# A change to a kernel

A Trainium2 kernel in Tile. Each change is traced through the code before it is run; then its result is given, and at the end why.

## The inputs

From the reference program:

~~~python
kernel_name = 'mk_gps_d2_gnn_r16_1be55d'
~~~

The reference program's inputs, by name, type and shape:

~~~text
x: float32 [625, 768]
src: int32 [10000]
dst: int32 [10000]
edge_type_8: int32 [10000]
L0_gnn_W1: float32 [8, 768, 768]
L0_gnn_root1: float32 [768, 768]
L0_gnn_b1: float32 [768]
L0_gnn_W2: float32 [8, 768, 768]
L0_gnn_root2: float32 [768, 768]
L0_gnn_b2: float32 [768]
L0_mix_W_qkv: float32 [768, 2304]
L0_mix_b_qkv: float32 [2304]
L0_mix_W_proj: float32 [768, 768]
L0_mix_b_proj: float32 [768]
L0_mix_random_features: float32 [256, 64]
L0_ffn_Wg: float32 [768, 8]
L0_ffn_bg: float32 [8]
L0_ffn_W1: float32 [8, 768, 192]
L0_ffn_b1: float32 [8, 192]
L0_ffn_W2: float32 [8, 192, 384]
L0_ffn_b2: float32 [8, 384]
L0_ffn_W3: float32 [8, 384, 768]
L0_ffn_b3: float32 [8, 768]
L1_gnn_W1: float32 [768, 1024]
L1_gnn_a_src1: float32 [4, 256]
L1_gnn_a_dst1: float32 [4, 256]
L1_gnn_b1: float32 [1024]
L1_gnn_g1: float32 [1024]
L1_gnn_be1: float32 [1024]
L1_gnn_Wr1: float32 [768, 1024]
L1_gnn_br1: float32 [1024]
L1_gnn_W2: float32 [1024, 768]
L1_gnn_a_src2: float32 [1, 768]
L1_gnn_a_dst2: float32 [1, 768]
L1_gnn_b2: float32 [768]
L1_gnn_g2: float32 [768]
L1_gnn_be2: float32 [768]
L1_gnn_Wr2: float32 [1024, 768]
L1_gnn_br2: float32 [768]
L1_mix_w_qkv: float32 [768, 2304]
L1_mix_w_proj: float32 [768, 768]
L1_mix_ln_in_g: float32 [768]
L1_mix_ln_in_b: float32 [768]
L1_mix_ln_out_g: float32 [768]
L1_mix_ln_out_b: float32 [768]
L1_ffn_router_w: float32 [768, 8]
L1_ffn_router_b: float32 [8]
L1_ffn_w1: float32 [8, 768, 1152]
L1_ffn_b1: float32 [8, 1152]
L1_ffn_w2: float32 [8, 1152, 768]
L1_ffn_b2: float32 [8, 768]
~~~

## The kernel

This version passes the check below. Parts that the changes do not touch are left out, as marked.

~~~python
from contextlib import ExitStack
import concourse.bass as bass
import concourse.tile as tile
from concourse import mybir
from concourse._compat import with_exitstack
F32 = mybir.dt.float32
BF16 = mybir.dt.bfloat16
I32 = mybir.dt.int32
AF = mybir.ActivationFunctionType
OP = mybir.AluOpType
AX = mybir.AxisListType
PSUM = bass.MemoryType.PSUM
DRAM = bass.MemoryType.DRAM
N = 625
T = 125
# ... lines 16 to 21 stand in the diff
EC = E // T
NR = 8
DQ = 5
SROW = NR * DQ * 128
TRASH = 628 * NR * DQ
TROWS = 25600
NEG = -1.0e30
NS = 17
SPARE = 625
LN_EPS = 1e-5
@with_exitstack
def kernel_body(ctx: ExitStack, tc: tile.TileContext, a: dict, out: bass.AP):
# ... lines 34 to 45 stand in the diff
    lane = const.tile([128, 128], F32, name="lane")
    nc.gpsimd.iota(lane, pattern=[[1, 128]], base=0, channel_multiplier=0,
                   allow_small_or_imprecise_dtypes=True)
    trash = const.tile([128, 1], F32, name="trash")
    nc.gpsimd.iota(trash, pattern=[[0, 1]], base=TRASH, channel_multiplier=1,
                   allow_small_or_imprecise_dtypes=True)
    spare = const.tile([128, 1], F32, name="spare")
# ... lines 53 to 62 stand in the diff
    nc.vector.tensor_scalar(upper_bf, jp, 0.0, None, op0=OP.is_gt)
    ones_bf = const.tile([128, 128], BF16, name="ones_bf")
# ... lines 65 to 70 stand in the diff
    nc.gpsimd.iota(steps, pattern=[[0, 8], [128, NB]], base=0, channel_multiplier=0,
                   allow_small_or_imprecise_dtypes=True)
    token = const.tile([128, NB], F32, name="token")
    nc.gpsimd.iota(token, pattern=[[T, NB]], base=-SPARE, channel_multiplier=1, allow_small_or_imprecise_dtypes=True)
    def ps_tile():
        return psum.tile([128, 2, 512], F32, name="ps")
    def slots(ps, rows, n=NB):
        return ps.rearrange("p a c -> p (a c)")[:rows].rearrange("p (b c) -> p b c", c=128)[:, :n, :T]
    def halves(t):
        return t.rearrange("p (a n) -> p a n", a=2)
    def blk(b):
        return slice(b * T, (b + 1) * T)
    def row(name, n, off=0):
        t = rowp.tile([128, 1024], F32, name="row")
        v = a[name]
        nc.sync.dma_start(t[:, :n], bass.AP(tensor=v.tensor, offset=v.offset + off, ap=[[0, 128], [1, n]]))
        return t[:, :n]
    def columns(name, rows, width):
        t = rowp.tile([128, 1024], F32, name="row")
        v = a[name]
        nc.sync.dma_start(t[:rows, :width], bass.AP(tensor=v.tensor, offset=v.offset, ap=[[width, rows], [1, width]]))
        ps = ps_tile()
        nc.tensor.transpose(ps[:width, 0, :rows], t[:rows, :width], ident[:rows, :rows])
        c = const.tile([width, rows], F32, name=f"cols_{name}")
        nc.vector.tensor_copy(c, ps[:width, 0, :rows])
        return c
    def slabs(w, cols, per, pool=None, bufs=None):
        v = w.rearrange("(k p) o -> p k o", p=128)
        nk = v.shape[1]
        tiles = []
        for k0 in range(0, nk, per):
            n = min(per, nk - k0)
            t = (pool or wpool).tile([128, 2304], F32, name="w", bufs=bufs)
            tv = t[:, : n * cols].rearrange("p (k o) -> p k o", k=n)
            nc.sync.dma_start(tv, v[:, k0 : k0 + n, :])
            tiles.append(tv)
        return lambda k: tiles[k // per][:, k % per, :]
    def evac(dst, src, i):
        if i % 2:
            nc.vector.tensor_copy(dst, src)
        else:
            nc.scalar.copy(dst, src)
    def to_columns(src, dst, nk):
        nc.vector.memset(dst[:, :, N:NP], 0.0)
        for k in range(nk):
            ps = ps_tile()
            s = slots(ps, 128)
# ... lines 118 to 123 stand in the diff
            for k in range(nk):
                nc.tensor.matmul(ps[:T, h, :width], xT[:, k, blk(b)], w_of(k)[:, h * width : (h + 1) * width],
                                 start=(k == 0), stop=(k == nk - 1))
        return ps[:T, :, :width]
    def column_matmul(xT, w_of, nk, c0, width=128):
        ps = ps_tile()
        for h in range(2):
            for k in range(nk):
# ... lines 132 to 157 stand in the diff
        for b in range(NB):
            nc.vector.tensor_mul(t[:, b, :], t[:, b, :], g[:T])
            nc.vector.tensor_add(t[:, b, :], t[:, b, :], be[:T])
    def top2(s):
        mine = s[:, :, :, None].to_broadcast([T, NB, 8, 8])
        other = s[:, :, None, :].to_broadcast([T, NB, 8, 8])
        gt = small.tile([T, NB, 8, 8], F32, name="tk_gt", bufs=1)
        eq = small.tile([T, NB, 8, 8], F32, name="tk_eq", bufs=1)
        nc.vector.tensor_tensor(gt, other, mine, op=OP.is_gt)
        nc.vector.tensor_tensor(eq, other, mine, op=OP.is_equal)
        nc.vector.tensor_mul(eq, eq, earlier[:T, None, :, :].to_broadcast([T, NB, 8, 8]))
        nc.vector.tensor_add(gt, gt, eq)
        sel = small.tile([T, NB, 8], F32, name="tk_sel")
        nc.vector.tensor_reduce(sel, gt, AX.X, OP.add)
        nc.vector.tensor_scalar(sel, sel, 1.5, None, op0=OP.is_lt)
        return sel
    def exp_shifted(s):
        m = small.tile([T, NB], F32, name="sm_m")
        nc.vector.tensor_reduce(m, s, AX.X, OP.max)
        e = small.tile([T, NB, 8], F32, name="sm_e")
        nc.vector.tensor_sub(e, s, m[:, :, None].to_broadcast([T, NB, 8]))
        nc.scalar.activation(e, e, AF.Exp)
        return e
    def normalised(e):
        s = small.tile([T, NB], F32, name="sm_s")
        nc.vector.tensor_reduce(s, e, AX.X, OP.add)
        nc.vector.reciprocal(s, s)
        p = small.tile([T, NB, 8], F32, name="sm_p")
        nc.vector.tensor_mul(p, e, s[:, :, None].to_broadcast([T, NB, 8]))
        return p
    def router(tT, wname, bname):
        wg = small.tile([128, KC, 8], F32, name="wg")
        nc.sync.dma_start(wg, a[wname].rearrange("(k p) e -> p k e", p=128))
        bg = row(bname, 8)
        ps = ps_tile()
        for b in range(NB):
            for k in range(KC):
                nc.tensor.matmul(ps[:T, 0, b * 8 : (b + 1) * 8], tT[:, k, blk(b)], wg[:, k, :],
                                 start=(k == 0), stop=(k == KC - 1))
        s = small.tile([T, NB, 8], F32, name="scores")
# ... lines 198 to 204 stand in the diff
            nc.tensor.transpose(s[:, b, :], gates[:, b, :], ident[:T, :T])
        gT = small.tile([8, NB, T], F32, name="gT", bufs=1)
        nc.scalar.copy(gT, s)
        b3 = rowp.tile([128, 1024], F32, name="row")
        nc.sync.dma_start(b3[:8, :D], a[bname])
        for b in range(NB):
            ps = ps_tile()
            for h in range(2):
                nc.tensor.matmul(ps[:T, h, :384], gT[:, b, :], b3[:8, h * 384 : (h + 1) * 384], start=True, stop=True)
            nc.vector.tensor_add(halves(x[:, b, :]), ps[:T, :, :384], halves(x[:, b, :]))
    def token_rows(dram_ap, tile_ap, store):
        for p in (slice(0, 112), slice(112, T)):
# ... lines 217 to 220 left out
    def by_token(d):
        return d[0 : N, :].rearrange("(b p) d -> p b d", p=T)
    def dispatch(pool, keep, sel, gates):
# ... lines 224 to 226 left out
        ps = ps_tile()
        rk = ps[:, 0, : (NB + 1) * 8]
        nc.tensor.matmul(rk, upper_bf[:T, :], selb.rearrange("p b e -> p (b e)"), start=True, stop=False)
        for b in range(NB):
            n = NB - b
            nc.tensor.matmul(rk[:, (b + 1) * 8 :].rearrange("p (b e) -> p b e", e=8), ones_bf[:T, :],
                             selb[:, b : b + 1, :].to_broadcast([T, n, 8]), start=False, stop=(b == NB - 1))
# ... lines 234 to 236 left out
        nc.vector.tensor_tensor(over, rank[:, NB, :, None].to_broadcast([128, 8, NB]), steps, op=OP.is_gt)
        nblk = pool.tile([128, 8], F32, name="d_nblk", bufs=1)
        nc.vector.tensor_reduce(nblk, over, AX.X, OP.add)
        pre = pool.tile([128, 8, 8], F32, name="d_pre", bufs=1)
        nc.vector.tensor_mul(pre, nblk[:, None, :].to_broadcast([128, 8, 8]), earlier)
        first = pool.tile([128, 8], F32, name="d_first", bufs=1)
        nc.vector.tensor_reduce(first, pre, AX.X, OP.add)
        last = pool.tile([128, 8], F32, name="d_last", bufs=1)
        nc.vector.tensor_add(last, first, nblk)
        es8 = pool.tile([128, NS, 8], F32, name="d_es8", bufs=1)
        nc.vector.tensor_tensor(es8, last[:, None, :].to_broadcast([128, NS, 8]),
                                slot_no[:, :, None].to_broadcast([128, NS, 8]), op=OP.is_le)
# ... lines 249 to 260 left out
        two = pool.tile([T, 2, NB], F32, name="d_two", bufs=1)
# ... lines 262 to 264 left out
        later = pool.tile([T, NB, 8], F32, name="d_later", bufs=1)
# ... lines 266 to 281 left out
        nc.vector.tensor_tensor(lane_hot, lane[:T, None, :].to_broadcast([T, 2 * NB, 128]),
                                part[:, 0, :, None].to_broadcast([T, 2 * NB, 128]), op=OP.is_equal)
        slot_hot = pool.tile([T, 2 * NB, NS], F32, name="d_slot", bufs=1)
        nc.vector.tensor_tensor(slot_hot, slot_no[:T, None, :].to_broadcast([T, 2 * NB, NS]),
                                part[:, 1, :, None].to_broadcast([T, 2 * NB, NS]), op=OP.is_equal)
        put = pool.tile([T, 2, 2 * NB, NS], F32, name="d_put", bufs=1)
        for i in range(2):
            nc.vector.tensor_mul(put[:, i], slot_hot,
                                 val[:, i].rearrange("p c b -> p (c b)")[:, :, None].to_broadcast([T, 2 * NB, NS]))
        ps = ps_tile()
# ... lines 292 to 294 left out
        idx = keep.tile([128, NS], I32, name="d_idx", bufs=1)
        nc.vector.tensor_scalar(idx, ps[:, 0, :NS], spare, None, op0=OP.add)
        gate = keep.tile([128, NS], F32, name="d_gate", bufs=1)
        nc.vector.tensor_copy(gate, ps[:, 0, NS : 2 * NS])
        return idx, gate, es_i, es_hot
    def expert_biases(pool, keep, es_hot, table, n, name):
        p = table.shape[0]
        prod = pool.tile([p, NS, n, 8], F32, name=f"{name}_prod", bufs=1)
        nc.vector.tensor_mul(prod, table.rearrange("p e c -> p c e")[:, None, :, :].to_broadcast([p, NS, n, 8]),
                             es_hot[:p, :, None, :].to_broadcast([p, NS, n, 8]))
        out_ = keep.tile([p, NS, n], F32, name=name, bufs=1)
        nc.vector.tensor_reduce(out_, prod, AX.X, OP.add)
        return out_
    def expert(w, ex):
        return w[bass.ds(ex, 1), :, :].rearrange("a r c -> (a r) c")
    def gather(dst, table_d, rows):
        nc.gpsimd.indirect_dma_start(out=dst, out_offset=None, in_=table_d,
                                     in_offset=bass.IndirectOffsetOnAxis(ap=rows, axis=0))
    def scatter_add(table_d, src, rows):
        nc.gpsimd.indirect_dma_start(out=table_d, out_offset=bass.IndirectOffsetOnAxis(ap=rows, axis=0),
                                     in_=src, in_offset=None, compute_op=OP.add)
    def to_slot_columns(src, n):
        ps = ps_tile()
        sl = ps.rearrange("p a c -> p (a c)")[:, : n * 128].rearrange("p (k c) -> p k c", c=128)
        for k in range(n):
            nc.tensor.transpose(sl[:, k, :], src[:, k * 128 : (k + 1) * 128], ident)
        return sl
    earlier = const.tile([128, 8, 8], F32, name="earlier")
    nc.gpsimd.iota(earlier, pattern=[[-1, 8], [1, 8]], base=0, channel_multiplier=0,
                   allow_small_or_imprecise_dtypes=True)
    nc.vector.tensor_scalar(earlier, earlier, 0.0, None, op0=OP.is_lt)
    bqk = columns("L0_mix_b_qkv", 12, 128)
# ... lines 327 to 364 stand in the diff
            nc.vector.tensor_single_scalar(lo_i, dst_i, 127, op=OP.bitwise_and)
            src_f = edges.tile([T, EC], F32, name="src_f")
            rel_f = edges.tile([T, EC], F32, name="rel_f")
            hi_f = edges.tile([T, EC], F32, name="hi_f")
# ... lines 369 to 379 stand in the diff
                for j in range(G):
                    nc.tensor.transpose(pk[:, j, :], key[:, g * G + j : g * G + j + 1].to_broadcast([T, T]),
                                        ident[:T, :T])
                same = ebat.tile([T, G, T], BF16, name="same")
                nc.vector.tensor_tensor(same, pk, key[:, c, None].to_broadcast([T, G, T]), op=OP.is_equal)
# ... lines 385 to 390 stand in the diff
                nc.vector.tensor_reduce(first, prior, AX.X, OP.add)
                nc.vector.tensor_scalar(first, first, 0.0, None, op0=OP.is_equal)
                rowf = ebat.tile([T, G], F32, name="rowf")
                nc.vector.tensor_scalar(rowf, key[:, c], trash[:T], None, op0=OP.subtract)
                nc.vector.tensor_mul(rowf, rowf, first)
                idx = vals.tile([T, G], I32, name="idx")
                nc.vector.tensor_scalar(idx, rowf, trash[:T], None, op0=OP.add)
                ps = ps_tile()
# ... lines 399 to 410 stand in the diff
            nc.sync.dma_start(rf[:, :, 64:], rfv)
            rfT = mix.tile([128, 256], F32, name="rfT", bufs=1)
            ps = ps_tile()
            for c in range(2):
# ... lines 415 to 426 stand in the diff
                qT = mix.tile([128, NP], F32, name="qT")
                kT = mix.tile([128, NP], F32, name="kT")
                nc.scalar.activation(halves(qT), column_matmul(xnT, wq, KC, hp * 128), AF.Identity,
# ... lines 430 to 435 stand in the diff
                    rows = slice(64 * j, 64 * j + 64)
                    phi_q = mix.tile([128, 2, NP], F32, name="phi_q")
                    phis.append(phi_q)
                    for c in range(2):
                        ps = ps_tile()
                        for h in range(2):
                            nc.tensor.matmul(ps[:, h, :NH], rfT[rows, c * 128 : (c + 1) * 128],
                                             qT[rows, h * NH : (h + 1) * NH], start=True, stop=True)
                        nc.scalar.activation(halves(phi_q[:, c, :]), ps[:, :, :NH], AF.Relu, scale=0.125)
                    phi_k = mix.tile([T, NB, 256], F32, name="phi_k")
                    for b0, n in ((0, 4), (4, 1)):
                        ps = ps_tile()
                        pf = ps.rearrange("p a c -> p (a c)")[:T].rearrange("p (b m) -> p b m", m=256)
                        for b in range(b0, b0 + n):
                            nc.tensor.matmul(pf[:, b - b0, :], kT[rows, blk(b)], rfT[rows, :], start=True, stop=True)
                        nc.vector.tensor_scalar(phi_k[:, b0 : b0 + n, :], pf[:, :n, :], 0.125, 0.0,
                                                op0=OP.mult, op1=OP.max)
# ... lines 453 to 457 left out
                                             v[:, b, head * 64 : (head + 1) * 64],
                                             start=(b == 0), stop=(b == NB - 1))
                kv = mix.tile([128, 4, 64], F32, name="kv")
                nc.vector.tensor_scalar(kv, pkv[:, 0, :256].rearrange("p (c d) -> p c d", c=4), 1.0 / 256.0, None,
                                        op0=OP.mult)
                ps = ps_tile()
                for j in range(2):
                    for h in range(2):
                        for c in range(2):
# ... lines 467 to 480 stand in the diff
                    ps = token_matmul(srcT, w_of, KC, b)
                    if into:
                        nc.vector.tensor_add(halves(acc[:, b, :]), ps, halves(acc[:, b, :]))
                        nc.vector.tensor_add(acc[:, b, :], acc[:, b, :], brow[:T])
# ... lines 485 to 527 stand in the diff
    with tc.tile_pool(name="moe0", bufs=2) as moe:
        t = moe.tile([T, NB, D], F32, name="t", bufs=1)
        layernorm(x, t, D)
        tT = moe.tile([128, KC, NP], F32, name="tT", bufs=1)
        to_columns(t, tT, KC)
        s = router(tT, "L0_ffn_Wg", "L0_ffn_bg")
        sel = top2(s)
# ... lines 535 to 547 stand in the diff
                for j in range(NB):
# ... lines 549 to 555 stand in the diff
            idx, gate, es_i, es_hot = dispatch(moe, moe, sel, gates)
            c1 = expert_biases(moe, moe, es_hot, fb1.rearrange("p (e c) -> p e c", e=8), 2, "c1")
            c2 = expert_biases(moe, moe, es_hot, fb2.rearrange("p (e c) -> p e c", e=8), 3, "c2")
            for b in range(NS):
                ex = nc.sync.value_load(es_i[0:1, b : b + 1], min_val=0, max_val=7)
                w12 = wpool.tile([128, 2304], F32, name="w")
                w1 = w12[:, :1152].rearrange("p (k o) -> p k o", k=KC)
                w2 = w12[:96, 1152:1920].rearrange("p (k o) -> p k o", k=2)
                nc.sync.dma_start(w1, expert(a["L0_ffn_W1"], ex).rearrange("(k p) o -> p k o", p=128))
# ... lines 565 to 569 left out
                gather(xg, tokens_d[0], idx[:, b : b + 1])
                xT = moe.tile([128, KC, 128], F32, name="xT", bufs=3)
                evac(xT, to_slot_columns(xg, KC), b)
                ps = ps_tile()
# ... lines 574 to 578 left out
                for c in range(2):
                    nc.tensor.transpose(ps[:96, 1, c * 128 : (c + 1) * 128], a1[:, c * 96 : (c + 1) * 96], ident)
                for c in range(2):
                    nc.scalar.activation(h1[:, c, :], ps[:96, 1, c * 128 : (c + 1) * 128], AF.Gelu, bias=c1[:, b, c : c + 1])
                ps = ps_tile()
# ... lines 584 to 588 left out
                for c in range(3):
                    nc.tensor.transpose(ps[:, 1, c * 128 : (c + 1) * 128], a2[:, c * 128 : (c + 1) * 128], ident)
# ... lines 591 to 593 left out
                ps = ps_tile()
# ... lines 595 to 601 left out
    with tc.tile_pool(name="lay1", bufs=1) as lay:
        xnT = lay.tile([128, KC, NP], F32, name="xnT1")
        with tc.tile_pool(name="big1", bufs=3) as big, tc.tile_pool(name="mix1", bufs=1) as mix:
            def big_nat1():
                return big.tile([128, NB * D], F32, name="big")[:T, :].rearrange("p (b d) -> p b d", b=NB)
            def big_col1():
                return big.tile([128, NB * D], F32, name="big")[:, : KC * NP].rearrange("p (k n) -> p k n", k=KC)
            xn = big_nat1()
# ... lines 610 to 618 left out
            def unit_rows(c0):
                t = big_nat1()
                w_of = slabs(wqkv[:, c0 : c0 + D], D, 3)
# ... lines 622 to 631 left out
            w_of = slabs(wqkv[:, 2 * D : 3 * D], D, 3)
# ... lines 633 to 650 left out
            w_of = slabs(a["L1_mix_w_proj"], D, 3)
            for b in range(NB):
                nc.vector.tensor_add(halves(x[:, b, :]), token_matmul(qT, w_of, KC, b), halves(x[:, b, :]))
        with tc.tile_pool(name="wide", bufs=3) as wide, tc.tile_pool(name="gat", bufs=2) as gat:
# ... lines 655 to 657 left out
            def attend(xl, heads, srcname, dstname, bname, dst):
                width = xl.shape[2]
# ... lines 660 to 669 left out
                for h in range(heads):
                    ps = ps_tile()
                    sl = slots(ps, T)
# ... lines 673 to 688 left out
                for b in range(NB):
                    po = ps_tile()
                    pof = po.rearrange("p a c -> p (a c)")[:T]
                    for h in range(heads):
# ... lines 693 to 701 left out
                        sl = slots(ps, T)
# ... lines 703 to 723 left out
            w_of = slabs(a["L1_gnn_W1"], 1024, 2)
            for b in range(NB):
                evac(halves(xl[:, b, :]), token_matmul(xnT, w_of, KC, b, 512), b)
            g1 = wide_nat(1024)
            attend(xl, 4, "L1_gnn_a_src1", "L1_gnn_a_dst1", "L1_gnn_b1", g1)
            layernorm(g1, g1, 1024)
            affine(g1, "L1_gnn_g1", "L1_gnn_be1", 1024)
            w_of = slabs(a["L1_gnn_Wr1"], 1024, 2)
            br = row("L1_gnn_br1", 1024)
            for b in range(NB):
                ps = token_matmul(xnT, w_of, KC, b, 512)
                nc.vector.scalar_tensor_tensor(halves(g1[:, b, :]), halves(g1[:, b, :]), 0.0, ps, op0=OP.max, op1=OP.add)
                nc.vector.tensor_add(g1[:, b, :], g1[:, b, :], br[:T])
            gT = wide.tile([128, 5120], F32, name="wide")[:, : 8 * NP].rearrange("p (k n) -> p k n", k=8)
            to_columns(g1, gT, 8)
            w_of = slabs(a["L1_gnn_Wr2"], D, 3)
            br = row("L1_gnn_br2", D)
            for b in range(NB):
                nc.vector.tensor_add(halves(x[:, b, :]), token_matmul(gT, w_of, 8, b), halves(x[:, b, :]))
                nc.vector.tensor_add(x[:, b, :], x[:, b, :], br[:T])
            xl = wide_nat(D)
            w_of = slabs(a["L1_gnn_W2"], D, 3)
            for b in range(NB):
                evac(halves(xl[:, b, :]), token_matmul(gT, w_of, 8, b), b)
            g2 = wide_nat(D)
            attend(xl, 1, "L1_gnn_a_src2", "L1_gnn_a_dst2", "L1_gnn_b2", g2)
            layernorm(g2, g2, D)
# ... lines 751 to 753 left out
    later.close()
    with tc.tile_pool(name="keep1", bufs=1) as keep:
        with tc.tile_pool(name="route1", bufs=1) as route:
            t = route.tile([T, NB, D], F32, name="t")
            layernorm(x, t, D)
            tT = route.tile([128, KC, NP], F32, name="tT")
            to_columns(t, tT, KC)
            token_rows(by_token(tokens_d[1]), t, True)
            s = router(tT, "L1_ffn_router_w", "L1_ffn_router_b")
            probs = normalised(exp_shifted(s))
            sel = top2(probs)
            gates = small.tile([T, NB, 8], F32, name="gates1")
# ... lines 766 to 772 stand in the diff
                ex = nc.sync.value_load(es_i[0:1, b : b + 1], min_val=0, max_val=7)
                w1_of = slabs(expert(a["L1_ffn_w1"], ex), 1152, 2, moe, 6)
                w2_of = slabs(expert(a["L1_ffn_w2"], ex), D, 3)
                xg = moe.tile([128, D], F32, name="xg")
                gather(xg, tokens_d[1], idx[:, b : b + 1])
                xT = moe.tile([128, KC, 128], F32, name="xT")
                evac(xT, to_slot_columns(xg, KC), b)
                hT = moe.tile([128, 9, 128], F32, name="hT")
                for q in range(3):
                    ps = ps_tile()
# ... lines 783 to 787 left out
                    for c in range(3):
                        nc.tensor.transpose(ps[:, 1, c * 128 : (c + 1) * 128], a1[:, c * 128 : (c + 1) * 128], ident)
# ... lines 790 to 793 left out
                ps = ps_tile()
# ... lines 795 to 798 left out
                nc.vector.tensor_scalar(halves(y), ps[:, :, :384], gate[:, b : b + 1], None, op0=OP.mult)
                scatter_add(sums_d[1], y, idx[:, b : b + 1])
        nc.sync.dma_start(out[0:624, :].rearrange("(p r) d -> p (r d)", p=48),
                          sums_d[1][0:624, :].rearrange("(p r) d -> p (r d)", p=48))
        nc.sync.dma_start(out[624:N, :], sums_d[1][624:N, :])
_INS = [
    "x", "src", "dst", "edge_type_8",
    "L0_gnn_W1", "L0_gnn_root1", "L0_gnn_b1", "L0_gnn_W2", "L0_gnn_root2", "L0_gnn_b2",
    "L0_mix_W_qkv", "L0_mix_b_qkv", "L0_mix_W_proj", "L0_mix_b_proj", "L0_mix_random_features",
    "L0_ffn_Wg", "L0_ffn_bg", "L0_ffn_W1", "L0_ffn_b1", "L0_ffn_W2", "L0_ffn_b2", "L0_ffn_W3", "L0_ffn_b3",
# ... lines 809 to 812 left out
    "L1_ffn_router_w", "L1_ffn_router_b", "L1_ffn_w1", "L1_ffn_b1", "L1_ffn_w2", "L1_ffn_b2",
# ... lines 814 to 831 left out
~~~

## The check

Each version is built for the chip and then run in the instruction-level simulator with its race detector on. The run must end, and the outputs must be finite and agree with the reference within bounds. A version can fail by a data race, a semaphore race, a deadlock, NaN or inf, wrong values, a read of memory that it has not written, or a refusal by the build. The simulator fills memory that was never written with NaN and refuses most reads of bytes that still belong to an earlier tile. Tile gives a tile its slot at its first write; tiles of one tag take their slots in the order in which the code first writes them, while other ready work may be reordered; a deadlock over slots is found when the kernel is built. The race detector takes semaphore waits and drains, with what follows from them, as order. Queue order serves between TensorE's matmuls and transposes, except in the row-tile case below; on another engine it does not order a compute instruction's write after an earlier compute instruction's read, whatever the distance. It also counts as data races, when nothing orders them, two engines on one PSUM bank and 32-partition quadrant, reads included; two matmuls from different row tiles of one tiling mode into one bank and quadrant; and two Pool instructions in which different Q7 cores both read or both write the same 16 partitions, the cores being counted from each operand's start partition. A wait on an engine's compute instruction covers its earlier compute instructions. Most reads of SBUF or PSUM bytes last written under another tensor's name are refused, padding included.

## Change 1, to the kernel above

~~~diff
--- before.py
+++ after.py
@@ -16,6 +16,7 @@
 NB = 5
 NH = 313
 NP = 2 * NH
+HC = 314
 D = 768
 KC = D // 128
 E = 10000
@@ -34,12 +35,19 @@
     nc = tc.nc
     const = ctx.enter_context(tc.tile_pool(name="const", bufs=1))
     wpool = ctx.enter_context(tc.tile_pool(name="wpool", bufs=5))
-    rowp = ctx.enter_context(tc.tile_pool(name="rowp", bufs=4))
+    rowp = ctx.enter_context(tc.tile_pool(name="rowp", bufs=3))
     small = ctx.enter_context(tc.tile_pool(name="small", bufs=2))
     psum = ctx.enter_context(tc.tile_pool(name="psum", bufs=4, space=PSUM))
     dram = ctx.enter_context(tc.tile_pool(name="dram", bufs=1, space=DRAM))
-    x = const.tile([T, NB, D], F32, name="x")
-    nc.sync.dma_start(x, a["x"].rearrange("(b p) d -> p b d", p=T))
+    xpool = ctx.enter_context(tc.tile_pool(name="xpool", bufs=1))
+    def tokens_tile():
+        return xpool.tile([T, NB, D], F32, name="x")
+    def load_x(t):
+        for b in range(NB):
+            for p in (slice(0, 112), slice(112, T)):
+                nc.sync.dma_start(t[p, b, :], a["x"][b * T : (b + 1) * T, :][p])
+    x_in = tokens_tile()
+    load_x(x_in)
     jp = const.tile([128, 128], F32, name="jp")
     nc.gpsimd.iota(jp, pattern=[[1, 128]], base=0, channel_multiplier=-1,
                    allow_small_or_imprecise_dtypes=True)
@@ -53,10 +61,8 @@
     nc.gpsimd.iota(spare, pattern=[[0, 1]], base=SPARE, channel_multiplier=1, allow_small_or_imprecise_dtypes=True)
     ident = const.tile([128, 128], F32, name="ident")
     nc.vector.tensor_scalar(ident, jp, 0.0, None, op0=OP.is_equal)
-    lower = const.tile([128, 128], F32, name="lower")
-    nc.vector.tensor_scalar(lower, jp, 0.0, None, op0=OP.is_lt)
     lower_bf = const.tile([128, 128], BF16, name="lower_bf")
-    nc.vector.tensor_copy(lower_bf, lower)
+    nc.vector.tensor_scalar(lower_bf, jp, 0.0, None, op0=OP.is_lt)
     ones = const.tile([128, 128], F32, name="ones")
     nc.vector.memset(ones, 1.0)
     upper_bf = const.tile([128, 128], BF16, name="upper_bf")
@@ -65,6 +71,8 @@
     nc.vector.memset(ones_bf, 1.0)
     slot_no = const.tile([128, NS], F32, name="slot_no")
     nc.gpsimd.iota(slot_no, pattern=[[1, NS]], base=0, channel_multiplier=0, allow_small_or_imprecise_dtypes=True)
+    digit_no = const.tile([128, NR * DQ], F32, name="digit_no")
+    nc.gpsimd.iota(digit_no, pattern=[[1, NR * DQ]], base=0, channel_multiplier=0, allow_small_or_imprecise_dtypes=True)
     expert_no = const.tile([128, 8], F32, name="expert_no")
     nc.gpsimd.iota(expert_no, pattern=[[1, 8]], base=0, channel_multiplier=0, allow_small_or_imprecise_dtypes=True)
     steps = const.tile([128, 8, NB], F32, name="steps")
@@ -118,6 +126,12 @@
             for b in range(NB):
                 nc.tensor.transpose(s[:, b, :], src[:, b, k * 128 : (k + 1) * 128], ident[:T, :T])
             evac(dst[:, k, :N].rearrange("p (b c) -> p b c", c=T), s, k)
+    def block_to_columns(src, dst, nk, b):
+        ps = ps_tile()
+        s = slots(ps, 128, nk)
+        for k in range(nk):
+            nc.tensor.transpose(s[:, k, :], src[:, b, k * 128 : (k + 1) * 128], ident[:T, :T])
+        evac(dst[:, :, blk(b)], s, b)
     def token_matmul(xT, w_of, nk, b, width=384):
         ps = ps_tile()
         for h in range(2):
@@ -132,26 +146,27 @@
                 nc.tensor.matmul(ps[:width, h, :NH], w_of(k)[:, c0 : c0 + width], xT[:, k, h * NH : (h + 1) * NH],
                                  start=(k == 0), stop=(k == nk - 1))
         return ps[:width, :, :NH]
-    def layernorm(src, dst, width):
+    def layernorm(src, dst, width, blocks=range(NB)):
         half = width // 2
-        st = small.tile([T, NB, 2, 6], F32, name="ln_st")
-        mv = small.tile([T, NB, 2], F32, name="ln_mv")
-        for b in range(NB):
+        n = len(blocks)
+        st = small.tile([T, NB, 2, 6], F32, name="ln_st", bufs=3)[:, :n]
+        mv = small.tile([T, NB, 2], F32, name="ln_mv", bufs=3)[:, :n]
+        for i, b in enumerate(blocks):
             for h in range(2):
-                nc.vector.bn_stats(st[:, b, h, :], src[:, b, h * half : (h + 1) * half])
-            nc.vector.bn_aggr(mv[:, b, :], st[:, b].rearrange("p a s -> p (a s)"))
-        v = small.tile([T, NB], F32, name="ln_v")
+                nc.vector.bn_stats(st[:, i, h, :], src[:, b, h * half : (h + 1) * half])
+            nc.vector.bn_aggr(mv[:, i, :], st[:, i].rearrange("p a s -> p (a s)"))
+        v = small.tile([T, NB], F32, name="ln_v", bufs=3)[:, :n]
         nc.vector.tensor_scalar(v, mv[:, :, 1], LN_EPS, None, op0=OP.add)
-        r = small.tile([T, NB], F32, name="ln_r")
+        r = small.tile([T, NB], F32, name="ln_r", bufs=3)[:, :n]
         nc.scalar.activation(r, v, AF.Sqrt)
         nc.vector.reciprocal(r, r)
-        q = small.tile([T, NB], F32, name="ln_q")
+        q = small.tile([T, NB], F32, name="ln_q", bufs=3)[:, :n]
         nc.vector.tensor_mul(q, r, r)
         nc.vector.tensor_mul(q, q, v)
         nc.vector.tensor_scalar(q, q, -0.5, 1.5, op0=OP.mult, op1=OP.add)
         nc.vector.tensor_mul(r, r, q)
-        for b in range(NB):
-            nc.vector.tensor_scalar(dst[:, b, :], src[:, b, :], mv[:, b, 0:1], r[:, b : b + 1],
+        for i, b in enumerate(blocks):
+            nc.vector.tensor_scalar(dst[:, b, :], src[:, b, :], mv[:, i, 0:1], r[:, i : i + 1],
                                     op0=OP.subtract, op1=OP.mult)
     def affine(t, gname, bname, width):
         g, be = row(gname, width), row(bname, width)
@@ -198,7 +213,7 @@
         nc.vector.tensor_add(s, ps[:T, 0, : NB * 8].rearrange("p (b e) -> p b e", e=8),
                              bg[:T, None, :].to_broadcast([T, NB, 8]))
         return s
-    def gated_bias(gates, bname):
+    def gated_bias(x, gates, bname):
         ps = ps_tile()
         s = slots(ps, 8)
         for b in range(NB):
@@ -327,38 +342,41 @@
     fb1 = columns("L0_ffn_b1", 16, 96)
     fb2 = columns("L0_ffn_b2", 24, 128)
     gb1 = columns("L1_ffn_b1", 72, 128)
-    table = dram.tile([TROWS, 128], F32, name="table")
+    tables = [dram.tile([TROWS, 128], F32, name=f"table{i}") for i in range(2)]
+    counts_d = [dram.tile([128, NB, DQ * 128], BF16, name=f"counts{r}") for r in range(NR)]
+    edges_d = dram.tile([NB, 128, DQ * 128], F32, name="edges")
+    degree_d = dram.tile([DQ * 128, NR], F32, name="degree")
     tokens_d = [dram.tile([SPARE + 128, D], F32, name=f"tokens{i}") for i in range(2)]
     sums_d = [dram.tile([SPARE + 128, D], F32, name=f"sums{i}") for i in range(2)]
     def load_counts(t, r):
-        nc.gpsimd.dma_start(t, bass.AP(tensor=table.tensor, offset=table.offset + r * DQ * 128,
-                                       ap=[[SROW, 128], [T * SROW, NB], [1, DQ * 128]]))
-    with tc.tile_pool(name="big0", bufs=3) as big:
-        def big_nat():
-            return big.tile([128, NB * D], F32, name="big")[:T, :].rearrange("p (b d) -> p b d", b=NB)
-        def big_col():
-            return big.tile([128, NB * D], F32, name="big")[:, : KC * NP].rearrange("p (k n) -> p k n", k=KC)
-        xn = big_nat()
-        layernorm(x, xn, D)
-        xnT = big_col()
-        to_columns(xn, xnT, KC)
+        for i, table in enumerate(tables):
+            nc.gpsimd.dma_start(t, bass.AP(tensor=table.tensor, offset=table.offset + r * DQ * 128,
+                                           ap=[[SROW, 128], [T * SROW, NB], [1, DQ * 128]]),
+                                accum_op=OP.add if i else OP.bypass)
+    rinv = const.tile([T, NB, NR], F32, name="rinv")
+    with tc.tile_pool(name="big0", bufs=1) as big:
+        xn = big.tile([T, NB, D], F32, name="tokens")
+        xnT = big.tile([128, KC, NP], F32, name="features")
+        nc.vector.memset(xnT[:, :, N:NP], 0.0)
         with ExitStack() as phase:
             edges = phase.enter_context(tc.tile_pool(name="edges", bufs=1))
             ebat = phase.enter_context(tc.tile_pool(name="ebat", bufs=2))
-            vals = phase.enter_context(tc.tile_pool(name="vals", bufs=5))
+            vals = phase.enter_context(tc.tile_pool(name="vals", bufs=8))
             mix = phase.enter_context(tc.tile_pool(name="mix", bufs=2))
             zero = edges.tile([128, 1280], F32, name="zero")
             nc.gpsimd.memset(zero, 0.0)
-            tflat = table.rearrange("(p a) b -> p (a b)", p=128)
-            for i in range(TROWS // 1280):
-                nc.scalar.dma_start(tflat[:, i * 1280 : (i + 1) * 1280], zero)
-            for d in tokens_d + sums_d:
-                nc.scalar.dma_start(d[SPARE : SPARE + 128, :], zero[:, :D])
             def edge_vector(name):
                 t = edges.tile([T, EC], I32, name=name)
-                nc.sync.dma_start(t, a[name].rearrange("(p c) -> p c", p=T))
+                nc.scalar.dma_start(t, a[name].rearrange("(p c) -> p c", p=T))
                 return t
             src_i, dst_i, rel_i = edge_vector("src"), edge_vector("dst"), edge_vector("edge_type_8")
+            for table in tables:
+                tflat = table.rearrange("(p a) b -> p (a b)", p=128)
+                for i in range(TROWS // 1280):
+                    nc.scalar.dma_start(tflat[:, i * 1280 : (i + 1) * 1280], zero)
+            for b in range(NB):
+                layernorm(x_in, xn, D, [b])
+                block_to_columns(xn, xnT, KC, b)
             hi_i = edges.tile([T, EC], I32, name="hi_i")
             lo_i = edges.tile([T, EC], I32, name="lo_i")
             nc.vector.tensor_single_scalar(hi_i, dst_i, 7, op=OP.logical_shift_right)
@@ -369,11 +387,14 @@
             lo_f = edges.tile([T, EC], F32, name="lo_f")
             for f, i in ((src_f, src_i), (rel_f, rel_i), (hi_f, hi_i), (lo_f, lo_i)):
                 nc.vector.tensor_copy(f, i)
+            digit = edges.tile([T, EC], F32, name="digit")
+            nc.vector.scalar_tensor_tensor(digit, rel_f, float(DQ), hi_f, op0=OP.mult, op1=OP.add)
             key = edges.tile([T, EC], F32, name="key")
-            nc.vector.scalar_tensor_tensor(key, src_f, float(NR), rel_f, op0=OP.mult, op1=OP.add)
-            nc.vector.scalar_tensor_tensor(key, key, float(DQ), hi_f, op0=OP.mult, op1=OP.add)
+            nc.vector.scalar_tensor_tensor(key, src_f, float(NR * DQ), digit, op0=OP.mult, op1=OP.add)
+            deg = edges.tile([128, NR * DQ], F32, name="deg")
+            nc.vector.memset(deg, 0.0)
             G = 4
-            for g in range(EC // G):
+            def count_edges(g):
                 c = slice(g * G, (g + 1) * G)
                 ps = ps_tile()
                 pk = ps[:T, 0, : G * T].rearrange("p (g j) -> p g j", g=G)
@@ -385,6 +406,9 @@
                 hot = ebat.tile([T, G, 128], BF16, name="hot")
                 nc.vector.tensor_tensor(hot, lane[:T, None, :].to_broadcast([T, G, 128]),
                                         lo_f[:, c, None].to_broadcast([T, G, 128]), op=OP.is_equal)
+                dig = ebat.tile([T, G, NR * DQ], BF16, name="dig")
+                nc.vector.tensor_tensor(dig, digit_no[:T, None, :].to_broadcast([T, G, NR * DQ]),
+                                        digit[:, c, None].to_broadcast([T, G, NR * DQ]), op=OP.is_equal)
                 prior = ebat.tile([T, G, T], BF16, name="prior")
                 nc.vector.tensor_mul(prior, same, lower_bf[:T, None, :T].to_broadcast([T, G, T]))
                 first = ebat.tile([T, G], F32, name="first")
@@ -399,12 +423,22 @@
                 pv = ps[:T, 0, :].rearrange("p (g j) -> p g j", g=G)
                 for j in range(G):
                     nc.tensor.matmul(pv[:, j, :], same[:, j, :], hot[:, j, :], start=True, stop=True)
+                for j in range(G):
+                    nc.tensor.matmul(ps[:, 1, : NR * DQ], hot[:, j, :], dig[:, j, :], start=(j == 0), stop=(j == G - 1))
                 val = vals.tile([T, G, 128], F32, name="val")
                 nc.scalar.copy(val, pv)
+                nc.vector.tensor_add(deg, ps[:, 1, : NR * DQ], deg)
                 for j in range(G):
                     nc.gpsimd.indirect_dma_start(
-                        out=table, out_offset=bass.IndirectOffsetOnAxis(ap=idx[:, j : j + 1], axis=0),
+                        out=tables[0 if g < 3 else j % 2],
+                        out_offset=bass.IndirectOffsetOnAxis(ap=idx[:, j : j + 1], axis=0),
                         in_=val[:, j, :], in_offset=None, compute_op=OP.add)
+            groups = iter(range(EC // G))
+            def count_more(n):
+                for _ in range(n):
+                    g = next(groups, None)
+                    if g is not None:
+                        count_edges(g)
             rf = mix.tile([128, 2, 128], F32, name="rf", bufs=1)
             rfv = a["L0_mix_random_features"].rearrange("(c p) d -> p c d", p=128)
             nc.sync.dma_start(rf[:, :, :64], rfv)
@@ -415,12 +449,14 @@
                 nc.tensor.transpose(ps[:, 0, c * 128 : (c + 1) * 128], rf[:, c, :], ident)
             nc.vector.tensor_copy(rfT, ps[:, 0, :256])
             wqkv = a["L0_mix_W_qkv"]
-            v = big_nat()
+            v = tokens_tile()
             w_of = slabs(wqkv[:, 2 * D : 3 * D], D, 3)
             bv = row("L0_mix_b_qkv", D, 2 * D)
+            count_more(3)
             for b in range(NB):
                 nc.vector.tensor_add(halves(v[:, b, :]), token_matmul(xnT, w_of, KC, b), halves(bv[:T]))
-            attnT = mix.tile([128, KC, NP], F32, name="attnT", bufs=1)
+                count_more(1)
+            attnT = big.tile([128, NB * D], F32, name="work")[:, : KC * NP].rearrange("p (k n) -> p k n", k=KC)
             wq = slabs(wqkv[:, 0:D], D, 3)
             wk = slabs(wqkv[:, D : 2 * D], D, 3)
             for hp in range(KC):
@@ -430,6 +466,7 @@
                                      bias=bqk[:, hp : hp + 1])
                 nc.vector.tensor_scalar(halves(kT), column_matmul(xnT, wk, KC, hp * 128),
                                         bqk[:, KC + hp : KC + hp + 1], None, op0=OP.add)
+                count_more(2)
                 pkv = ps_tile()
                 phis = []
                 for j in range(2):
@@ -467,14 +504,49 @@
                             nc.tensor.matmul(ps[64 * j : 64 * j + 64, h, :NH], kv[:, 2 * j + c, :],
                                              phis[j][:, c, h * NH : (h + 1) * NH], start=(c == 0), stop=(c == 1))
                 evac(halves(attnT[:, hp, :]), ps[:, :, :NH], hp)
+            count_more(EC)
+            for d in tokens_d + sums_d:
+                nc.scalar.dma_start(d[SPARE : SPARE + 128, :], zero[:, :D])
+            nc.scalar.dma_start(degree_d.rearrange("(h p) r -> p r h", p=128), deg.rearrange("p (r h) -> p r h", h=DQ))
+            nc.scalar.dma_start(rinv, degree_d[0:N, :].rearrange("(b p) r -> p b r", p=T))
+            nc.vector.tensor_scalar(rinv, rinv, 1.0, None, op0=OP.max)
+            nc.vector.reciprocal(rinv, rinv)
+            most = edges.tile([128, 1], F32, name="most")
+            nc.vector.tensor_reduce(most, deg, AX.X, OP.max)
+            ps = ps_tile()
+            nc.tensor.transpose(ps[:1, 0, :128], most, ident)
+            many = const.tile([1, 1], F32, name="many")
+            nc.vector.tensor_reduce(many, ps[:1, 0, :128], AX.X, OP.max)
+            nc.vector.tensor_scalar(many, many, 256.0, None, op0=OP.is_ge)
+            many_i = const.tile([1, 1], I32, name="many_i")
+            nc.vector.tensor_copy(many_i, many)
+            any_many = nc.values_load(many_i[0:1, 0:1], min_val=0, max_val=1)
+            x = tokens_tile()
+            load_x(x)
             bp = row("L0_mix_b_proj", D)
             nc.vector.tensor_add(x, x, bp[:T, None, :].to_broadcast([T, NB, D]))
             w_of = slabs(a["L0_mix_W_proj"], D, 3)
             for b in range(NB):
                 nc.vector.tensor_add(halves(x[:, b, :]), token_matmul(attnT, w_of, KC, b), halves(x[:, b, :]))
         with tc.tile_pool(name="rel", bufs=2) as rel:
-            rinv = rel.tile([128, NR, NP], F32, name="rinv", bufs=1)
-            def rgcn(src, srcT, acc, into, wname, rname, bname, first):
+            def split(src, parts, b):
+                for h in range(2):
+                    c = slice(h * 384, (h + 1) * 384)
+                    rest = rel.tile([T, 384], F32, name="rest", bufs=1)
+                    nc.scalar.copy(parts[:, b, 0, c], src[:, b, c])
+                    nc.vector.tensor_sub(rest, src[:, b, c], parts[:, b, 0, c])
+                    nc.scalar.copy(parts[:, b, 1, c], rest)
+                    nc.vector.tensor_sub(parts[:, b, 2, c], rest, parts[:, b, 1, c])
+            def through(aggs, w_of, acc, r):
+                for b in range(NB):
+                    ps = ps_tile()
+                    for h in range(2):
+                        for k in range(KC):
+                            nc.tensor.matmul(ps[:T, h, :384], aggs[k][:, blk(b)], w_of(k)[:, h * 384 : (h + 1) * 384],
+                                             start=(k == 0), stop=(k == KC - 1))
+                    nc.vector.scalar_tensor_tensor(halves(acc[:, b, :]), ps[:T, :, :384], rinv[:, b, r : r + 1],
+                                                   halves(acc[:, b, :]), op0=OP.mult, op1=OP.add)
+            def rgcn(src, parts, srcT, acc, into, wname, rname, bname, first):
                 w_of = slabs(a[rname], D, 3)
                 brow = row(bname, D)
                 for b in range(NB):
@@ -485,43 +557,62 @@
                     else:
                         nc.vector.tensor_add(halves(acc[:, b, :]), ps, halves(brow[:T]))
                 for r in range(NR):
-                    cnt = rel.tile([128, NB, DQ * 128], F32, name="cnt")
-                    load_counts(cnt, r)
+                    cnt = rel.tile([128, NB, DQ * 128], BF16, name="cnt")
+                    if first:
+                        exact = rel.tile([128, NB, DQ * 128], F32, name="exact", bufs=1)
+                        load_counts(exact, r)
+                        nc.vector.tensor_copy(cnt, exact)
+                        nc.scalar.dma_start(counts_d[r], cnt)
+                        nc.gpsimd.dma_start(edges_d.rearrange("b p c -> p b c"), exact, accum_op=OP.add if r else OP.bypass)
+                    else:
+                        nc.scalar.dma_start(cnt, counts_d[r])
                     w_of = slabs(a[wname][r], D, 3)
-                    if first:
-                        ps = ps_tile()
-                        for h in range(2):
-                            for b in range(NB):
-                                nc.tensor.matmul(ps[:, h, :NH], ones[:T, :], cnt[:T, b, h * NH : (h + 1) * NH],
-                                                 start=(b == 0), stop=(b == NB - 1))
-                        nc.vector.tensor_scalar(halves(rinv[:, r, :]), ps[:, :, :NH], 1.0, None, op0=OP.max)
-                        nc.vector.reciprocal(rinv[:, r, :], rinv[:, r, :])
                     aggs = []
                     for k in range(KC):
                         ps = ps_tile()
                         for h in range(2):
                             for b in range(NB):
-                                nc.tensor.matmul(ps[:, h, :NH], src[:, b, k * 128 : (k + 1) * 128],
-                                                 cnt[:T, b, h * NH : (h + 1) * NH],
-                                                 start=(b == 0), stop=(b == NB - 1))
-                        agg = rel.tile([128, NP], F32, name="agg", bufs=8)
-                        nc.vector.tensor_mul(halves(agg), ps[:, :, :NH], halves(rinv[:, r, :]))
+                                for i in range(3):
+                                    nc.tensor.matmul(ps[:, h, :HC], parts[:, b, i, k * 128 : (k + 1) * 128],
+                                                     cnt[:T, b, h * HC : (h + 1) * HC],
+                                                     start=(b == 0 and i == 0), stop=(b == NB - 1 and i == 2))
+                        agg = rel.tile([128, 2 * HC], F32, name="agg", bufs=7)
+                        evac(halves(agg), ps[:, :, :HC], k)
                         aggs.append(agg)
-                    for b in range(NB):
-                        ps = ps_tile()
-                        for h in range(2):
-                            for k in range(KC):
-                                nc.tensor.matmul(ps[:T, h, :384], aggs[k][:, blk(b)],
-                                                 w_of(k)[:, h * 384 : (h + 1) * 384],
-                                                 start=(k == 0), stop=(k == KC - 1))
-                        nc.vector.tensor_add(halves(acc[:, b, :]), ps[:T, :, :384], halves(acc[:, b, :]))
-            hid = big_nat()
-            rgcn(xn, xnT, hid, False, "L0_gnn_W1", "L0_gnn_root1", "L0_gnn_b1", True)
+                    through(aggs, w_of, acc, r)
+                with tc.If(any_many > 0):
+                    for r in range(NR):
+                        lost = rel.tile([128, NB, DQ * 128], F32, name="exact", bufs=1)
+                        load_counts(lost, r)
+                        cnt = rel.tile([128, NB, DQ * 128], BF16, name="cnt")
+                        nc.scalar.dma_start(cnt, counts_d[r])
+                        nc.vector.tensor_sub(lost, lost, cnt)
+                        w_of = slabs(a[wname][r], D, 3)
+                        aggs = []
+                        for k in range(KC):
+                            ps = ps_tile()
+                            for h in range(2):
+                                for b in range(NB):
+                                    nc.tensor.matmul(ps[:, h, :HC], src[:, b, k * 128 : (k + 1) * 128],
+                                                     lost[:T, b, h * HC : (h + 1) * HC],
+                                                     start=(b == 0), stop=(b == NB - 1))
+                            agg = rel.tile([128, 2 * HC], F32, name="agg", bufs=7)
+                            evac(halves(agg), ps[:, :, :HC], k)
+                            aggs.append(agg)
+                        through(aggs, w_of, acc, r)
+            parts = rel.tile([T, NB, 3, D], BF16, name="parts", bufs=1)
+            for b in range(NB):
+                split(xn, parts, b)
+            hid = big.tile([128, NB * D], F32, name="work")[:T, :].rearrange("p (b d) -> p b d", b=NB)
+            rgcn(xn, parts, xnT, hid, False, "L0_gnn_W1", "L0_gnn_root1", "L0_gnn_b1", True)
+            hidT = big.tile([128, KC, NP], F32, name="features")
+            nc.vector.memset(hidT[:, :, N:NP], 0.0)
+            parts = rel.tile([T, NB, 3, D], BF16, name="parts", bufs=1)
             for b in range(NB):
                 nc.vector.tensor_scalar(hid[:, b, :], hid[:, b, :], 0.0, None, op0=OP.max)
-            hidT = big_col()
-            to_columns(hid, hidT, KC)
-            rgcn(hid, hidT, x, True, "L0_gnn_W2", "L0_gnn_root2", "L0_gnn_b2", False)
+                block_to_columns(hid, hidT, KC, b)
+                split(hid, parts, b)
+            rgcn(hid, parts, hidT, x, True, "L0_gnn_W2", "L0_gnn_root2", "L0_gnn_b2", False)
     later = ctx.enter_context(ExitStack())
     multp = later.enter_context(tc.tile_pool(name="multp", bufs=1))
     mult = multp.tile([T, NB, N], F32, name="mult")
@@ -535,13 +626,9 @@
         e = exp_shifted(s)
         nc.vector.tensor_mul(e, e, sel)
         gates = normalised(e)
-        with tc.tile_pool(name="cnts", bufs=2) as cnts:
-            msum = cnts.tile([128, NB, DQ * 128], F32, name="msum", bufs=1)
-            load_counts(msum, 0)
-            for r in range(1, NR):
-                cnt = cnts.tile([128, NB, DQ * 128], F32, name="cnt")
-                load_counts(cnt, r)
-                nc.vector.tensor_add(msum[:T], msum[:T], cnt[:T])
+        with tc.tile_pool(name="msums", bufs=1) as msums:
+            msum = msums.tile([128, NB, DQ * 128], F32, name="msum")
+            nc.scalar.dma_start(msum, edges_d.rearrange("b p c -> p b c"))
             for b in range(NB):
                 ps = ps_tile()
                 sl = slots(ps, T)
@@ -549,7 +636,7 @@
                     nc.tensor.transpose(sl[:, j, :], msum[:T, j, blk(b)], ident[:T, :T])
                 evac(mult[:, b, :].rearrange("p (j c) -> p j c", c=T), sl, b)
                 nc.vector.tensor_add(mult[:, b, blk(b)], mult[:, b, blk(b)], ident[:T, :T])
-        gated_bias(gates, "L0_ffn_b3")
+        gated_bias(x, gates, "L0_ffn_b3")
         token_rows(by_token(sums_d[0]), x, True)
         token_rows(by_token(tokens_d[0]), t, True)
         with tc.tile_pool(name="work0", bufs=2) as moe:
@@ -766,7 +853,7 @@
             nc.vector.tensor_mul(gates, probs, sel)
             idx, gate, es_i, es_hot = dispatch(route, keep, sel, gates)
             c1 = expert_biases(route, keep, es_hot, gb1.rearrange("p (e c) -> p e c", e=8), 9, "c1")
-            gated_bias(gates, "L1_ffn_b2")
+            gated_bias(x, gates, "L1_ffn_b2")
             token_rows(by_token(sums_d[1]), x, True)
         with tc.tile_pool(name="moe1", bufs=2) as moe:
             for b in range(NS):
~~~

### Trace

1. The diff, in order.
 - `HC = 314`; `rowp` bufs go from 4 to 3; `x` becomes tag "x" of `xpool` (bufs=1), loaded by `load_x`.
 - `lower` goes; `lower_bf` is written directly; `digit_no` [128,40] is new.
 - `block_to_columns` transposes one token block. `layernorm` takes `blocks`, with its tags at bufs=3. `gated_bias` takes `x`.
 - There are two DRAM tables, `counts_d`, `edges_d` and `degree_d`; `load_counts` becomes bypass plus an accumulating DMA.
 - `big0` now has tags "tokens", "features" and "work"; `vals` has bufs=8; `count_edges` is interleaved through `count_more`.
 - `deg`, `many` and `any_many` are new; `rinv` becomes a const tile [T, NB, NR] read from `degree_d`. `rgcn` uses bf16 `parts` and `cnt`, with a `tc.If` remainder.
 - `mult` is built from `edges_d`.

2. Slot of tag "x": can bufs=1 close a cycle? The first writes come in the order `x_in`, `v`, `x`. `x_in` is read only by the five `layernorm(x_in, xn, D, [b])` calls. `v` is first written by its bias add, after those in code. Its last readers are the kv matmuls in the `hp` loop. `x = tokens_tile(); load_x(x)` follows the loop and reloads from DRAM, so nothing needs an old holder after a newer one is written. The slices 0:112 and 112:125 over five blocks fill all T rows.

3. `big0` tags. "features" holds `xnT`, then `hidT`; the last reads of `xnT` are the q/k column matmuls and the root matmul of the first `rgcn`. The `hidT` memset stands after that call. "work" holds `attnT` (3756 of 3840 columns), then `hid`; the projection reads `attnT` before `hid` is written. In `xnT`, columns 0..624 come from blocks 0..4 and 625 from the memset. `halves(attnT[:, hp, :])` writes all 626. No unwritten column is left.

4. `block_to_columns`, b=0: `slots(ps, 128, 6)` puts k=0..3 in bank 0 and k=4,5 in bank 1, with 125 of every 128 columns used. One engine evacuates [128,6,125] into `dst[:, :, 0:125]`. At b=4 it is 500:625. The shapes match.

5. `layernorm` with blocks [3]: n=1, `st[:, 0]`, `mv[:, 0, 0:1]` and `r[:, 0:1]`, while src and dst use b=3. With the default range, i equals b as before.

6. Edge counting. EC = 10000/125 = 80, G=4, so there are 20 groups. `count_more` runs 3, then 5, then up to 2 in each of six trips (12), making exactly 20; `count_more(EC)` finds none left, and `next(groups, None)` covers that. `key` = src*40 + rel*5 + hi is unchanged. Trash rows are 25120..25244, below 25600. Twenty 1280-column fills per table cover 25600*128 elements exactly.

7. Do two accumulating scatters overlap? In one scatter, first occurrences have distinct rows and the others go to a distinct trash row per partition. Scatters into one table are accesses to one DRAM tile, which Tile orders by completion. Different tables share no bytes. The Trainium skill's DMA page warns that an accumulate must wait for an earlier access's semaphore; those dependencies supply that wait. Groups 0..2 use table 0, later groups j%2; summing both restores the full count.

8. PSUM in `count_edges`. `pv` fills bank 0 and the degree group `ps[:, 1, :40]` fills bank 1, with start at j=0 and stop at j=3. ScalarE reads bank 0 and VectorE bank 1, so there is no collision. `hot` [125,128] is stationary and `dig` [125,40] moving, both bf16, giving [128,40]. The four `pv` matmuls each start and stop on disjoint columns and do not accumulate, so clearing the bits is harmless.

9. Degree. `deg[lo, r*5+h]` goes to `degree_d[h*128+lo, r]` through `"(h p) r -> p r h"`; shapes are [128,8,5] on both sides. All 640 rows are written. The read returns [125,5,8], so `rinv[p,b,r]` belongs to dst b*125+p. The DRAM side steps 1024 elements in its last dim: 5120 one-element runs, about 320 per engine. The Trainium skill's DMA page says such a last dim lowers to one descriptor per element, slow yet legal, and its 65,535 limit is far away. A builder refusal of this pattern is not visible in the printed lines and stays a residual doubt.

10. Flag. `most` is [128,1]; its transpose writes [1,128] in PSUM; max, `is_ge` 256 and an int copy follow. A table entry cannot exceed its (dst, rel) degree, so flag 0 means every count is below 256, exact in bf16. `many_i` is a const tile written before the load. The counting DMAs on Pool do not depend on `any_many`, so a Pool wait there closes no cycle.

11. `load_counts`. The bypass writes all of [128,5,640]; then the add on the same tile follows by its WAW dependency. Both issue from GpSimd, the engine which the accumulate needs. The largest source row is (500+127)*40+39 = 25119, inside the table and below the trash.

12. `rgcn` values. Columns h*314 .. up to 628 lie within 640; `agg` is [128,628] and `blk(4)` ends at 625. Fifteen bf16 matmuls accumulate per half in its own bank. The three bf16 pieces of `split` together carry about 24 bits of the fp32 value. Scaling moved from `agg` to the output row, where `rinv[:, b, r:r+1]` is per dst, so linearity keeps the mean. `acc` was initialised by the root pass.

13. `rel` slots. `exact` has bufs=1: its readers are the cast and the `edges_d` DMA, and the next r waits for them. `agg` has bufs=7 with six live. `parts` has bufs=1: the second is written after the first `rgcn`. Inside the If, `lost` reuses "exact", `cnt` its two slots and `slabs` takes two `w` tiles per relation from the five wpool slots; no outer tile needed there must be released later. `src` (`xn` or `hid`) is still alive. `edges_d` bypasses at r=0, adds for 1..7, and is read whole by `msum`.

14. `rowp` at 3: printed users hold one or two rows (`affine` two, `brow` one). The rows of `attend` are in left-out lines, so nothing further is claimed.

15. Space. `rel`: 12800+12800+17584+23040+1536 = 67760 against 65664 before; `rowp` gives back 4096 and `big0` 336. The mix pool loses 15024 while `vals` adds about 6.2 KiB. Each of these phases ends lower.

16. `gated_bias(x, ...)` is updated at both calls. The spare rows of `tokens_d` and `sums_d` are now zeroed after the counting, still before any gather or scatter in the printed code.

17. Weighing: no fault was followed to a failure. The riskiest new access is the two-table accumulate feeding `cnt`; the line that closes it is `accum_op=OP.add if i else OP.bypass`, with Tile's tracking of the one tile. The strided degree store and the If are the remaining build risks. The forecast is a pass.

Verdict before the run: it passes the check (chance of passing: 70 in 100).

### Result

The version passed the check. It also gave the right result on a Trainium2 chip.

## Why change 1 passed

A near version was refused by the build:

~~~text
ValueError: Not enough space for pool "rel" with 82.75 kb per partition, max_allocated=0 in MemoryType.SB. There was 53.9375 kb per partition left
  Pool allocated at kernel.py:532
  line 919, in kernel: kernel_body(tc, args, out)
~~~

From that version to this one (the hunks that bear on the fault; one other is left out):

~~~diff
--- before.py
+++ after.py
@@ -345,11 +345,13 @@
     tables = [dram.tile([TROWS, 128], F32, name=f"table{i}") for i in range(2)]
     counts_d = [dram.tile([128, NB, DQ * 128], BF16, name=f"counts{r}") for r in range(NR)]
+    edges_d = dram.tile([NB, 128, DQ * 128], F32, name="edges")
     degree_d = dram.tile([DQ * 128, NR], F32, name="degree")
     tokens_d = [dram.tile([SPARE + 128, D], F32, name=f"tokens{i}") for i in range(2)]
     sums_d = [dram.tile([SPARE + 128, D], F32, name=f"sums{i}") for i in range(2)]
-    def load_counts(t, i, r):
-        table = tables[i]
-        nc.gpsimd.dma_start(t, bass.AP(tensor=table.tensor, offset=table.offset + r * DQ * 128,
-                                       ap=[[SROW, 128], [T * SROW, NB], [1, DQ * 128]]))
+    def load_counts(t, r):
+        for i, table in enumerate(tables):
+            nc.gpsimd.dma_start(t, bass.AP(tensor=table.tensor, offset=table.offset + r * DQ * 128,
+                                           ap=[[SROW, 128], [T * SROW, NB], [1, DQ * 128]]),
+                                accum_op=OP.add if i else OP.bypass)
     rinv = const.tile([T, NB, NR], F32, name="rinv")
     with tc.tile_pool(name="big0", bufs=1) as big:
@@ -527,14 +529,13 @@
             for b in range(NB):
                 nc.vector.tensor_add(halves(x[:, b, :]), token_matmul(attnT, w_of, KC, b), halves(x[:, b, :]))
-        later = ctx.enter_context(ExitStack())
-        multp = later.enter_context(tc.tile_pool(name="multp", bufs=1, side="right"))
-        msum = multp.tile([T, NB, DQ * 128], F32, name="msum")
         with tc.tile_pool(name="rel", bufs=2) as rel:
             def split(src, parts, b):
-                rest = rel.tile([T, D], F32, name="rest", bufs=1)
-                nc.scalar.copy(parts[:, b, 0, :], src[:, b, :])
-                nc.vector.tensor_sub(rest, src[:, b, :], parts[:, b, 0, :])
-                nc.scalar.copy(parts[:, b, 1, :], rest)
-                nc.vector.tensor_sub(parts[:, b, 2, :], rest, parts[:, b, 1, :])
+                for h in range(2):
+                    c = slice(h * 384, (h + 1) * 384)
+                    rest = rel.tile([T, 384], F32, name="rest", bufs=1)
+                    nc.scalar.copy(parts[:, b, 0, c], src[:, b, c])
+                    nc.vector.tensor_sub(rest, src[:, b, c], parts[:, b, 0, c])
+                    nc.scalar.copy(parts[:, b, 1, c], rest)
+                    nc.vector.tensor_sub(parts[:, b, 2, c], rest, parts[:, b, 1, c])
             def through(aggs, w_of, acc, r):
                 for b in range(NB):
@@ -546,10 +547,4 @@
                     nc.vector.scalar_tensor_tensor(halves(acc[:, b, :]), ps[:T, :, :384], rinv[:, b, r : r + 1],
                                                    halves(acc[:, b, :]), op0=OP.mult, op1=OP.add)
-            def counts_of(r, pool):
-                one = pool.tile([128, NB, DQ * 128], F32, name="one", bufs=1)
-                two = pool.tile([128, NB, DQ * 128], F32, name="two", bufs=1)
-                load_counts(one, 0, r)
-                load_counts(two, 1, r)
-                return one, two
             def rgcn(src, parts, srcT, acc, into, wname, rname, bname, first):
                 w_of = slabs(a[rname], D, 3)
@@ -565,10 +560,11 @@
                     cnt = rel.tile([128, NB, DQ * 128], BF16, name="cnt")
                     if first:
-                        one, two = counts_of(r, rel)
-                        nc.vector.tensor_add(cnt, one, two)
+                        exact = rel.tile([128, NB, DQ * 128], F32, name="exact", bufs=1)
+                        load_counts(exact, r)
+                        nc.vector.tensor_copy(cnt, exact)
                         nc.scalar.dma_start(counts_d[r], cnt)
+                        nc.gpsimd.dma_start(edges_d.rearrange("b p c -> p b c"), exact, accum_op=OP.add if r else OP.bypass)
                     else:
                         nc.scalar.dma_start(cnt, counts_d[r])
-                        nc.gpsimd.tensor_add(msum, msum, cnt[:T])
                     w_of = slabs(a[wname][r], D, 3)
                     aggs = []
@@ -581,35 +577,31 @@
                                                      cnt[:T, b, h * HC : (h + 1) * HC],
                                                      start=(b == 0 and i == 0), stop=(b == NB - 1 and i == 2))
-                        agg = rel.tile([128, 2 * HC], F32, name="agg", bufs=8)
+                        agg = rel.tile([128, 2 * HC], F32, name="agg", bufs=7)
                         evac(halves(agg), ps[:, :, :HC], k)
                         aggs.append(agg)
                     through(aggs, w_of, acc, r)
                 with tc.If(any_many > 0):
-                    with tc.tile_pool(name="more", bufs=1) as more:
-                        for r in range(NR):
-                            one, two = counts_of(r, rel if first else more)
-                            cnt = rel.tile([128, NB, DQ * 128], BF16, name="cnt")
-                            nc.vector.tensor_add(one, one, two)
-                            nc.scalar.dma_start(cnt, counts_d[r])
-                            nc.vector.tensor_sub(one, one, cnt)
-                            if not first:
-                                nc.vector.tensor_add(msum, msum, one[:T])
-                            w_of = slabs(a[wname][r], D, 3)
-                            aggs = []
-                            for k in range(KC):
-                                ps = ps_tile()
-                                for h in range(2):
-                                    for b in range(NB):
-                                        nc.tensor.matmul(ps[:, h, :HC], src[:, b, k * 128 : (k + 1) * 128],
-                                                         one[:T, b, h * HC : (h + 1) * HC],
-                                                         start=(b == 0), stop=(b == NB - 1))
-                                agg = rel.tile([128, 2 * HC], F32, name="agg", bufs=8)
-                                evac(halves(agg), ps[:, :, :HC], k)
-                                aggs.append(agg)
-                            through(aggs, w_of, acc, r)
+                    for r in range(NR):
+                        lost = rel.tile([128, NB, DQ * 128], F32, name="exact", bufs=1)
+                        load_counts(lost, r)
+                        cnt = rel.tile([128, NB, DQ * 128], BF16, name="cnt")
+                        nc.scalar.dma_start(cnt, counts_d[r])
+                        nc.vector.tensor_sub(lost, lost, cnt)
+                        w_of = slabs(a[wname][r], D, 3)
+                        aggs = []
+                        for k in range(KC):
+                            ps = ps_tile()
+                            for h in range(2):
+                                for b in range(NB):
+                                    nc.tensor.matmul(ps[:, h, :HC], src[:, b, k * 128 : (k + 1) * 128],
+                                                     lost[:T, b, h * HC : (h + 1) * HC],
+                                                     start=(b == 0), stop=(b == NB - 1))
+                            agg = rel.tile([128, 2 * HC], F32, name="agg", bufs=7)
+                            evac(halves(agg), ps[:, :, :HC], k)
+                            aggs.append(agg)
+                        through(aggs, w_of, acc, r)
             parts = rel.tile([T, NB, 3, D], BF16, name="parts", bufs=1)
             for b in range(NB):
                 split(xn, parts, b)
-            nc.gpsimd.memset(msum, 0.0)
             hid = big.tile([128, NB * D], F32, name="work")[:T, :].rearrange("p (b d) -> p b d", b=NB)
             rgcn(xn, parts, xnT, hid, False, "L0_gnn_W1", "L0_gnn_root1", "L0_gnn_b1", True)
@@ -622,4 +614,6 @@
                 split(hid, parts, b)
             rgcn(hid, parts, hidT, x, True, "L0_gnn_W2", "L0_gnn_root2", "L0_gnn_b2", False)
+    later = ctx.enter_context(ExitStack())
+    multp = later.enter_context(tc.tile_pool(name="multp", bufs=1))
     mult = multp.tile([T, NB, N], F32, name="mult")
     with tc.tile_pool(name="moe0", bufs=2) as moe:
~~~

The deciding place is the SBUF space of pool `rel`, and the deciding rule is the builder message's: a pool must fit in what is left per partition.

In the near version `rest` takes 3072 bytes, `parts` 23040, two `cnt` 12800, `one` and `two` 25600, and eight `agg` 8 × 2528 = 20224, each 2512 rounded up to 32. That is 84736 bytes, exactly the 82.75 kb of the message, against 53.9375 kb, or 55232 bytes, left.

In the passing version `load_counts` builds the sum inside one tile with `accum_op=OP.add if i else OP.bypass`, so a single `exact` with `bufs=1` replaces `one` and `two` (−12800). The halved `rest` saves 1536 and `agg` at `bufs=7` saves 2528, leaving 67872.

Accumulating into `edges_d` also removes the resident `msum` (12800 bytes), and `multp` is opened only after `rel` closes. In the near version `multp` also held `mult` (12500 bytes, 12512 padded), since a pool is sized for all its tags. By recount 55232 + 12800 + 12512 = 80544 bytes are then left, a margin of 12672 bytes. Going back to two fp32 staging tiles (+12800), or opening `multp` with `msum` before `rel`, would alone be refused; the full `rest` (+1536) or an eighth `agg` (+2528) would alone still fit (not run). Seven `agg` slots still suffice, since `through` uses six at a time.

The accumulating DMAs issue from `nc.gpsimd`, where the Trainium skill's DMA page puts them. Both DMAs write one tile, so Tile makes the add wait for the bypass.

The trace in hindsight. The forecast was right. Step 15 decided the space question: set against the passing kernel's totals, the `rel` phase ends lower. Several of its figures are false. "67760" should be 67872, because seven `agg` tiles take 2528 bytes each, as the message's 82.75 kb confirms; "65664 before" is likewise 65856 with 2528-byte slots. With the same padding the 336 of `big0` is 320 and the 15024 of the mix pool is 15040. "about 6.2 KiB" for `vals` is 6240 bytes, 6.1 KiB. The step never formed the absolute total, so the margin, less than one fp32 count tile, went unseen.

Steps 11 and 13 closed the accumulation and the slot reuse. Step 14 rested on left-out lines of `attend`. The result settles step 9's doubt about the one-element degree store: the build accepts it.

To carry over. When a change adds staging tiles to a pool opened beside other live pools, add up its tags with per-slot padding and `bufs`, and count tiles kept alive across it; here one more full-size count tile would not have fitted.
